# A change to a kernel

A Trainium2 kernel in raw Bass. Each change is traced through the code before it is run; then its result is given, and at the end why.

## The inputs

From the reference program:

~~~python
kernel_name = 'mk_adaln_d1_jaxref_r8_784c1a'
~~~

The reference program's inputs, by name, type and shape:

~~~text
L0_attn_x: float32 [4, 512, 128]
L0_attn_Wq: float32 [128, 128]
L0_attn_Wk: float32 [128, 128]
L0_attn_Wv: float32 [128, 128]
L0_attn_Wg: float32 [128, 128]
L0_attn_Wo: float32 [128, 128]
L0_attn_gn_w: float32 [128]
L0_attn_gn_b: float32 [128]
L0_ffn_W1: float32 [8, 128, 256]
L0_ffn_b1: float32 [8, 256]
L0_ffn_W3: float32 [8, 128, 256]
L0_ffn_b3: float32 [8, 256]
L0_ffn_W2: float32 [8, 256, 128]
L0_ffn_b2: float32 [8, 128]
L0_ffn_Wg: float32 [128, 8]
L0_ffn_bg: float32 [8]
L0_ffn_Wf: float32 [128, 128]
L0_ffn_bf: float32 [128]
L0_c: float32 [4, 128]
L0_wmod: float32 [128, 768]
~~~

## The kernel

This version passes the check below.

~~~python
from contextlib import ExitStack
import numpy as np
import concourse.bass as bass
from concourse import mybir
F32 = mybir.dt.float32
F32R = mybir.dt.float32r
ALU = mybir.AluOpType
ACT = mybir.ActivationFunctionType
AX = mybir.AxisListType
P = 128
NB = 4
S = 512
C = S // P
D = 128
H = 16
DH = D // H
NE = 8
HID = 256
KB = HID // P
EPS = 1e-5
TOPK = 2
U = NE * KB
WK, WKR, WQ, WQR, WG, WV = range(6)
SA, CA, SB, CB = range(4)
GA, GB = range(2)
def shape_constants():
    inv_freq = (np.float32(1.0) / np.float32(10000.0) ** (np.arange(0, DH, 2, dtype=np.float32) / np.float32(DH))).astype(np.float32)
    freqs = np.arange(S, dtype=np.float32)[:, None] * inv_freq[None, :]
    emb = np.concatenate([freqs, freqs], axis=-1).astype(np.float64)
    sign = np.where(np.arange(DH) < DH // 2, -1.0, 1.0)
    cos = np.tile(np.cos(emb).T, (H, 1)).astype(np.float32)
    sin = np.tile((np.sin(emb) * sign).T, (H, 1)).astype(np.float32)
    gamma = np.repeat(1.0 - 2.0 ** (-5.0 - np.arange(H)), DH)[:, None].astype(np.float32)
    scale = DH ** -0.5
    row_head, row_dim = np.divmod(np.arange(D), DH)
    gather = np.zeros((D, DH, D))
    for dv in range(DH):
        same = row_head[:, None] == row_head[None, :]
        gather[:, dv, :] = same * ((row_dim[None, :] == dv) - 1.0 / DH) * scale
    mean = (row_head[:, None] == np.arange(H)[None, :]) / DH
    ident = np.eye(P)
    later = np.tile((np.arange(NE)[None, :] > np.arange(NE)[:, None]).reshape(1, -1), (P, 1))
    parts = [ident, cos, sin, mean, gamma, later, gather.reshape(D, -1)]
    return np.ascontiguousarray(np.concatenate(parts, axis=1), dtype=np.float32)
CONST_WIDTHS = [P, S, S, H, 1, NE * NE, DH * D]
CONST_AT = [sum(CONST_WIDTHS[:i]) for i in range(len(CONST_WIDTHS) + 1)]
def build(nc, x, w_att, wo_t, gn, w1, b1_t, w3, b3_t, w2, b2, wg, bg, wf, bf, c_t, wmod, consts, out):
    with ExitStack() as ctx:
        def sb(name, *shape, dt=F32):
            return ctx.enter_context(nc.sbuf_tensor(name, [P, *shape], dt))
        def sem(name):
            return ctx.enter_context(nc.semaphore(name))
        cst = sb("cst", CONST_AT[-1])
        ident, cos, sin, mean16, gamma, later, gather = [cst[:, a:b] for a, b in zip(CONST_AT, CONST_AT[1:])]
        gather = gather.rearrange("p (v d) -> p v d", v=DH)
        later = later.rearrange("p (i j) -> p i j", i=NE)
        wat = sb("wat", 6, D)
        wat_hi = sb("wat_hi", 6, D, dt=F32R)
        wat_lo = sb("wat_lo", 6, D, dt=F32R)
        wv_hi = sb("wv_hi", DH, H, DH, dt=F32R)
        wv_lo = sb("wv_lo", DH, H, DH, dt=F32R)
        wo_sb = sb("wo_sb", D)
        gn_sb = sb("gn_sb", 2)
        w13 = sb("w13", 2, NE, HID)
        w13_hi = sb("w13_hi", 2, NE, HID, dt=F32R)
        w13_lo = sb("w13_lo", 2, NE, HID, dt=F32R)
        b13 = sb("b13", 2, U)
        w2_sb = sb("w2_sb", U, D)
        b2_sb = sb("b2_sb", D)
        wg_sb = sb("wg_sb", NE)
        bg_bc = sb("bg_bc", NE)
        wf_sb = sb("wf_sb", D)
        bf_bc = sb("bf_bc", D)
        ct_sb = sb("ct_sb", NB)
        wmod_sb = sb("wmod_sb", 6, D)
        sct = sb("sct", NB)
        sc_bc = sb("sc_bc", NB, P)
        mod = sb("mod", 4, NB)
        gmod = sb("gmod", 2, NB, D)
        gb_bf = sb("gb_bf", NB, D)
        eps = sb("eps", 1)
        xs = sb("xs", NB, C, D)
        stats = sb("stats", 2, 2, C, 6)
        mv = sb("mv", 2, 2, C, 2)
        sd = sb("sd", 2, 2, C)
        rstd = sb("rstd", 2, 2, C)
        xn = sb("xn", 2, C, D)
        h_t = sb("h_t", S)
        h_hi = sb("h_hi", 2, S, dt=F32R)
        h_lo = sb("h_lo", 2, S, dt=F32R)
        rope = sb("rope", 4, S)
        khat = sb("khat", 2, S)
        qhat = sb("qhat", 2, S)
        gate = sb("gate", 2, S)
        kv = sb("kv", 2, S)
        state = sb("state", 3, S)
        qs = sb("qs", 3, S)
        o_sb = sb("o_sb", S)
        o_sq = sb("o_sq", S)
        gsd = sb("gsd", C * H)
        grs = sb("grs", C * H)
        grs_bc = sb("grs_bc", C, D)
        z1 = sb("z1", S)
        z3 = sb("z3", S)
        att = sb("att", C, D)
        x2 = sb("x2", 2, C, D)
        x2f = sb("x2f", 2, C, D)
        h2_t = sb("h2_t", S)
        h2_hi = sb("h2_hi", 2, S, dt=F32R)
        h2_lo = sb("h2_lo", 2, S, dt=F32R)
        lg = sb("lg", 3, C, NE)
        lmax = sb("lmax", C)
        lsum = sb("lsum", C)
        lrec = sb("lrec", C)
        prob = sb("prob", 2, C, NE)
        cmp = sb("cmp", 5, C, NE, NE)
        rank = sb("rank", C, NE)
        gw = sb("gw", 2, C, NE)
        gw_t = sb("gw_t", S)
        stage = w13[:].rearrange("p w e h -> p (w e h)").rearrange("p (n s) -> p n s", s=S)
        h1b, hu, hs = stage[:, 0:2], stage[:, 2:4], stage[:, 4:8]
        yg = sb("yg", 2, C, D)
        acc = sb("acc", 2, C, D)
        mix_t = sb("mix_t", S)
        ffg = sb("ffg", C, D)
        g_raw, g_sign, g_abs = acc[:], yg[:], x2f[:]
        ps = ctx.enter_context(nc.psum_tensor("ps", [P, 8, S], F32))
        H1, H3, Y, O, V, M = [ps[:, 0, :], ps[:, 1, :]], [ps[:, 2, :], ps[:, 3, :]], ps[:, 4, :], ps[:, 5, :], ps[:, 6, :], ps[:, 7, :]
        def tiled(ap):
            return ap.rearrange("p (c d) -> p c d", c=C)
        def tile(ap, c):
            return ap[:, c * P:(c + 1) * P]
        def by_head(w):
            return w[:, WV].bitcast(F32).rearrange("p (h v) -> p h v", h=H).unsqueeze(3).to_broadcast([P, H, DH, DH])
        x_in = [sem(f"x_in{b}") for b in range(NB)]
        wat_in, cst_in, gather_in, mod_in, w13_in, w2_in, small_in = map(sem, ["wat_in", "cst_in", "gather_in", "mod_in", "w13_in", "w2_in", "small_in"])
        eps_set = sem("eps_set")
        sct_ready, scb_ready, mod_ps, mod_ready, gmod_ps, gmod_steps, gbbf_ready = map(sem, [
            "sct_ready", "scb_ready", "mod_ps", "mod_ready", "gmod_ps", "gmod_steps", "gbbf_ready"])
        wv_ready = sem("wv_ready")
        wat_hi_ready, wat_lo_ready, w13_hi_ready, w13_lo_ready = map(sem, ["wat_hi_ready", "wat_lo_ready", "w13_hi_ready", "w13_lo_ready"])
        ln_chain = [sem("ln1_chain"), sem("ln2_chain")]
        sd_ready = [sem("sd1_ready"), sem("sd2_ready")]
        xn_ready = [sem("xn1_ready"), sem("xn2_ready")]
        xt_ps = sem("xt_ps")
        h_ready, h_hi_ready, h_lo_ready = map(sem, ["h_ready", "h_hi_ready", "h_lo_ready"])
        k_ps, q_ps, g_ps, rope_k, rope_q, khat_ready, qhat_ready, gate_ready = map(sem, [
            "k_ps", "q_ps", "g_ps", "rope_k", "rope_q", "khat_ready", "qhat_ready", "gate_ready"])
        v_ps, kv_ready, state_ready, qs_ready, o_step = map(sem, ["v_ps", "kv_ready", "state_ready", "qs_ready", "o_step"])
        osb_ready, osq_ready, var_ps, gsd_ready, grs_ready, grsbc_ready, grst_ps = map(sem, [
            "osb_ready", "osq_ready", "var_ps", "gsd_ready", "grs_ready", "grsbc_ready", "grst_ps"])
        z1_ready, z3_ready, wo_ps, att_ready, x2_ready, x2f_ready = map(sem, [
            "z1_ready", "z3_ready", "wo_ps", "att_ready", "x2_ready", "x2f_ready"])
        x2t_ps, h2_ready, h2_hi_ready, h2_lo_ready = map(sem, ["x2t_ps", "h2_ready", "h2_hi_ready", "h2_lo_ready"])
        lg_ps, lg_steps, exp_ready, ahead_ready, gw_ready, gwt_ps, gwt_ready, b2_ps, acc_set = map(sem, [
            "lg_ps", "lg_steps", "exp_ready", "ahead_ready", "gw_ready", "gwt_ps", "gwt_ready", "b2_ps", "acc_set"])
        h1_ps, h3_ps, h1b_ready, hu_ready, hs_ready, y_ps, yg_ready, acc_step = map(sem, [
            "h1_ps", "h3_ps", "h1b_ready", "hu_ready", "hs_ready", "y_ps", "yg_ready", "acc_step"])
        mixt_ps, mixt_ready, ff_ps, ffg_ready, res_ready, stored = map(sem, [
            "mixt_ps", "mixt_ready", "ff_ps", "ffg_ready", "res_ready", "stored"])
        LN1, NRM1, HT, PK, PQ, PG, DV0 = -2, -1, 0, 1, 2, 3, 4
        SQ = DV0 + DH + 1
        VAR, RSD, RST, WO, NRM2, LN2, LOG, TOP, RANK, GWT, B2 = [SQ + i for i in (1, 2, 6, 7, 8, 9, 10, 11, 12, 13, 14)]
        BACK = [U * b - LOG for b in range(NB)]
        FRONT = [BACK[0] + RST - RSD - 1, -12, BACK[2], BACK[3]]
        MIXT, FF = U + 5, U + 6
        DOWN = 3
        SLOTS = range(FRONT[0] + LN1, NB * U + FF - U + 1)
        SPLIT = FRONT[0] + DV0 + DH + 1
        def at(g, s):
            base = FRONT if s < RST else BACK
            return base.index(g - s) if g - s in base else None
        def closing(g, s):
            b, r = divmod(g - s, U)
            return b if r == 0 and 0 <= b < NB else None
        BANK = {"H10": H1[0], "H11": H1[1], "H30": H3[0], "H31": H3[1], "Y": Y, "O": O, "V": V, "M": M}
        K_BANKS, Q_BANKS = (("H10", "H11"), ("M", "V")), (("H30", "H31"), ("M", "V"))
        AHEAD = 2
        def v_bank(b, v):
            return "Y" if b < AHEAD and v % 2 else "V"
        def each_pair(b):
            pr = prob[:, b % 2]
            return pr.unsqueeze(2).to_broadcast([P, C, NE, NE]), pr.unsqueeze(3).to_broadcast([P, C, NE, NE])
        block = ctx.enter_context(nc.Block())
        @block.sync
        def _(sp):
            sp.dma_start(xs[:, 0], x[0].rearrange("(c p) d -> p c d", p=P)).then_inc(x_in[0], 16)
            sp.dma_start(wat[:], w_att).then_inc(wat_in, 16)
            sp.dma_start(cst[:, :CONST_AT[-2]], consts[:, :CONST_AT[-2]]).then_inc(cst_in, 16)
            sp.dma_start(gather, consts[:, CONST_AT[-2]:].rearrange("p (v d) -> p v d", v=DH)).then_inc(gather_in, 16)
            for dst, src in enumerate((w1, w3)):
                sp.dma_start(w13[:, dst], src.rearrange("e d h -> d e h")).then_inc(w13_in, 16)
            for b in range(1, NB):
                sp.dma_start(xs[:, b], x[b].rearrange("(c p) d -> p c d", p=P)).then_inc(x_in[b], 16)
            sp.dma_start(wo_sb[:], wo_t).then_inc(small_in, 16)
            sp.dma_start(gn_sb[:], gn).then_inc(small_in, 16)
            sp.dma_start(wg_sb[:], wg).then_inc(small_in, 16)
            sp.dma_start(bg_bc[:], bg.to_broadcast([P, NE])).then_inc(small_in, 16)
            sp.dma_start(b2_sb[0:NE, :], b2).then_inc(small_in, 16)
            sp.dma_start(wf_sb[:], wf).then_inc(small_in, 16)
            sp.dma_start(bf_bc[:], bf.to_broadcast([P, D])).then_inc(small_in, 16)
            sp.dma_start(b13[:, 0], b1_t).then_inc(small_in, 16)
            sp.dma_start(b13[:, 1], b3_t).then_inc(small_in, 16)
            sp.dma_start(w2_sb[:], w2.rearrange("e (k p) d -> p (e k) d", p=P)).then_inc(w2_in, 16)
            for b in range(NB):
                sp.wait_ge(res_ready, b + 1)
                sp.dma_start(out[b].rearrange("(c p) d -> p c d", p=P), x2f[:, b % 2]).then_inc(stored, 16)
            sp.wait_ge(stored, 16 * NB)
        SMALL = 9 * 16
        LG = 9
        LNC = 2 * C + 1
        @block.tensor
        def _(pe):
            reader = {}
            def take(bank):
                if bank in reader:
                    pe.wait_ge(*reader.pop(bank))
            def split3(dst, w_hi, w_lo, m_hi, m_lo):
                nc.tensor.matmul(dst, w_hi, m_hi, start=True, stop=False)
                nc.tensor.matmul(dst, w_hi, m_lo, start=False, stop=False)
                return nc.tensor.matmul(dst, w_lo, m_hi, start=False, stop=True)
            pe.wait_ge(mod_in, 32)
            pe.wait_ge(sct_ready, 1)
            for i, j in ((SA, 0), (CA, 1), (SB, 3), (CB, 4)):
                mm = nc.tensor.matmul(M[:, i * NB:(i + 1) * NB], wmod_sb[:, j, :], sct[:], start=True, stop=True)
            mm.then_inc(mod_ps, 1)
            reader["M"] = (mod_ready, 2)
            def project(bank, w, b):
                return split3(bank, wat_hi[:, w], wat_lo[:, w], h_hi[:, b % 2], h_lo[:, b % 2])
            for g in SLOTS:
                if (b := at(g, HT)) is not None:
                    if b == 0:
                        pe.wait_ge(cst_in, 16)
                    pe.wait_ge(xn_ready[0], C * (b + 1))
                    take("M")
                    for c in range(C):
                        mm = nc.tensor.transpose(tile(M, c), xn[:, 0, c, :], ident)
                    mm.then_inc(xt_ps, 1)
                    reader["M"] = (h_ready, b + 1)
                    if b == 0:
                        pe.wait_ge(scb_ready, 1)
                        for bank, j in ((O, 2), (V, 5)):
                            for row in range(NB):
                                mm = nc.tensor.matmul(tile(bank, row), sc_bc[:, row, :], wmod_sb[:, j, :], start=True, stop=True)
                            mm.then_inc(gmod_ps, 1)
                        reader["O"] = (gmod_steps, 1)
                        reader["V"] = (gmod_steps, 2)
                for step, names, weights, done, read in ((PK, K_BANKS, (WK, WKR), k_ps, rope_k), (PQ, Q_BANKS, (WQ, WQR), q_ps, rope_q)):
                    if (b := at(g, step)) is not None:
                        if b == 0 and step == PK:
                            pe.wait_ge(wat_hi_ready, 1)
                            pe.wait_ge(wat_lo_ready, 1)
                        pe.wait_ge(h_hi_ready, b + 1)
                        pe.wait_ge(h_lo_ready, b + 1)
                        for i in range(2):
                            name = names[b >= AHEAD][i]
                            take(name)
                            project(BANK[name], weights[i], b).then_inc(done, 1)
                            reader[name] = (read, 2 * b + 1 + i)
                if (b := at(g, VAR)) is not None:
                    pe.wait_ge(osq_ready, b + 1)
                    take("M")
                    for c in range(C):
                        mm = nc.tensor.matmul(M[:, c * H:(c + 1) * H], tile(o_sq, c), mean16, start=True, stop=True)
                    mm.then_inc(var_ps, 1)
                    reader["M"] = (gsd_ready, b + 1)
                if (b := at(g, RST)) is not None:
                    pe.wait_ge(grsbc_ready, b + 1)
                    take("M")
                    for c in range(C):
                        mm = nc.tensor.transpose(tile(M, c), grs_bc[:, c, :], ident)
                    mm.then_inc(grst_ps, 1)
                    reader["M"] = (z1_ready, b + 1)
                if (b := at(g, WO)) is not None:
                    if b == 0:
                        pe.wait_ge(small_in, SMALL)
                    pe.wait_ge(z3_ready, b + 1)
                    take("M")
                    for c in range(C):
                        mm = nc.tensor.matmul(tile(M, c), tile(z3, c), wo_sb[:], start=True, stop=True)
                    mm.then_inc(wo_ps, 1)
                    reader["M"] = (att_ready, b + 1)
                if (b := at(g, LN2)) is not None:
                    pe.wait_ge(xn_ready[1], C * (b + 1))
                    take("M")
                    for c in range(C):
                        mm = nc.tensor.transpose(tile(M, c), xn[:, 1, c, :], ident)
                    mm.then_inc(x2t_ps, 1)
                    reader["M"] = (h2_ready, b + 1)
                if (b := at(g, LOG)) is not None:
                    pe.wait_ge(h2_ready, b + 1)
                    take("M")
                    for c in range(C):
                        mm = nc.tensor.matmul(M[:, c * NE:(c + 1) * NE], tile(h2_t, c), wg_sb[:], start=True, stop=True)
                    mm.then_inc(lg_ps, 1)
                    reader["M"] = (lg_steps, LG * b + 1)
                if (b := at(g, GWT)) is not None:
                    pe.wait_ge(gw_ready, b + 1)
                    take("M")
                    for c in range(C):
                        mm = nc.tensor.transpose(tile(M[0:NE], c), gw[:, b % 2, c, :], ident)
                    mm.then_inc(gwt_ps, 1)
                    reader["M"] = (gwt_ready, b + 1)
                if (b := at(g, B2)) is not None:
                    pe.wait_ge(gwt_ready, b + 1)
                    take("M")
                    for c in range(C):
                        mm = nc.tensor.matmul(tile(M, c), tile(gw_t[0:NE], c), b2_sb[0:NE, :], start=True, stop=True)
                    mm.then_inc(b2_ps, 1)
                    reader["M"] = (acc_set, b + 1)
                if (b := closing(g, MIXT)) is not None:
                    pe.wait_ge(acc_step, NE * (b + 1))
                    take("M")
                    for c in range(C):
                        mm = nc.tensor.transpose(tile(M, c), acc[:, b % 2, c, :], ident)
                    mm.then_inc(mixt_ps, 1)
                    reader["M"] = (mixt_ready, b + 1)
                if (b := closing(g, FF)) is not None:
                    pe.wait_ge(mixt_ready, b + 1)
                    take("M")
                    for c in range(C):
                        mm = nc.tensor.matmul(tile(M, c), tile(mix_t, c), wf_sb[:], start=True, stop=True)
                    mm.then_inc(ff_ps, 1)
                    reader["M"] = (ffg_ready, b + 1)
                if (b := at(g, PG)) is not None:
                    take("V")
                    project(V, WG, b).then_inc(g_ps, 1)
                    reader["V"] = (gate_ready, b + 1)
                for v in range(DH + 2):
                    if (b := at(g, DV0 + v)) is not None:
                        if v < DH:
                            name = v_bank(b, v)
                            take(name)
                            rep = [w[:, v].rearrange("p h d -> p (h d)") for w in (wv_hi, wv_lo)]
                            if b == 0 and v == 0:
                                pe.wait_ge(wv_ready, 2)
                            split3(BANK[name], rep[0], rep[1], h_hi[:, b % 2], h_lo[:, b % 2]).then_inc(v_ps, 1)
                            reader[name] = (kv_ready, DH * b + v + 1)
                        if v >= 2:
                            if v == 2:
                                take("O")
                            if b == 0 and v == 2:
                                pe.wait_ge(gather_in, 16)
                            n = DH * b + v - 2
                            pe.wait_ge(qs_ready, n + 1)
                            nc.tensor.matmul(O, gather[:, v - 2, :], qs[:, n % 3], start=(v == 2), stop=(v == DH + 1)).then_inc(o_step, 1)
                            if v == DH + 1:
                                reader["O"] = (osb_ready, b + 1)
                if 0 <= g < NB * U:
                    b, u = divmod(g, U)
                    e, k = divmod(u, KB)
                    if u == 0:
                        pe.wait_ge(h2_lo_ready, b + 1)
                        pe.wait_ge(h2_hi_ready, b + 1)
                    if g == 0:
                        pe.wait_ge(w13_hi_ready, NE)
                        pe.wait_ge(w13_lo_ready, NE)
                    if g < 2:
                        take(f"H1{g}")
                    else:
                        pe.wait_ge(h1b_ready, g - 1)
                    hid = slice(k * P, (k + 1) * P)
                    split3(H1[g % 2], w13_hi[:, 0, e, hid], w13_lo[:, 0, e, hid], h2_hi[:, b % 2], h2_lo[:, b % 2]).then_inc(h1_ps, 1)
                    if g < 2:
                        take(f"H3{g}")
                    else:
                        pe.wait_ge(hu_ready, g - 1)
                    split3(H3[g % 2], w13_hi[:, 1, e, hid], w13_lo[:, 1, e, hid], h2_hi[:, b % 2], h2_lo[:, b % 2]).then_inc(h3_ps, 1)
                if g >= DOWN and (g - DOWN) % KB == 0 and (ex := (g - DOWN) // KB) < NB * NE:
                    pe.wait_ge(hs_ready, KB * ex + KB)
                    if ex == 0:
                        pe.wait_ge(w2_in, 16)
                        take("Y")
                    else:
                        pe.wait_ge(yg_ready, ex)
                    for c in range(C):
                        for k in range(KB):
                            mm = nc.tensor.matmul(tile(Y, c), tile(hs[:, (KB * ex + k) % 4], c), w2_sb[:, (ex % NE) * KB + k, :],
                                                  start=(k == 0), stop=(k == KB - 1))
                    mm.then_inc(y_ps, 1)
        @block.vector
        def _(dve):
            def over(ap):
                return ap.unsqueeze(2).to_broadcast([P, C, NE])
            def token_stats(src, b, which):
                chain, st, mo = ln_chain[which], stats[:, b % 2, which], mv[:, b % 2, which]
                for c in range(C):
                    nc.vector.bn_stats(st[:, c, :], src[:, c, :]).then_inc(chain, 1)
                for c in range(C):
                    dve.wait_ge(chain, LNC * b + c + 1)
                    nc.vector.bn_aggr(mo[:, c, :], st[:, c, :]).then_inc(chain, 1)
            def normalise(src, b, which):
                chain, mo, r = ln_chain[which], mv[:, b % 2, which], rstd[:, b % 2, which]
                dve.wait_ge(sd_ready[which], b + 1)
                nc.vector.reciprocal(r, sd[:, b % 2, which]).then_inc(chain, 1)
                dve.wait_ge(chain, LNC * (b + 1))
                for c in range(C):
                    nc.vector.tensor_scalar(xn[:, which, c, :], src[:, c, :], mo[:, c, 0:1], r[:, c:c + 1],
                                            ALU.subtract, ALU.mult).then_inc(xn_ready[which], 1)
            nc.vector.memset(eps[:], EPS).then_inc(eps_set, 1)
            for g in SLOTS:
                if 1 <= g < NB * U + 1:
                    n = g - 1
                    if n == 0:
                        dve.wait_ge(small_in, SMALL)
                    dve.wait_ge(h3_ps, n + 1)
                    dve.wait_ge(h1b_ready, n + 1)
                    if n >= 2:
                        dve.wait_ge(hs_ready, n - 1)
                    nc.vector.scalar_tensor_tensor(hu[:, n % 2], H3[n % 2], b13[:, 1, n % U:n % U + 1], h1b[:, n % 2],
                                                   ALU.add, ALU.mult).then_inc(hu_ready, 1)
                if g > DOWN and (g - DOWN - 1) % KB == 0 and (ex := (g - DOWN - 1) // KB) < NB * NE:
                    b, e = divmod(ex, NE)
                    dve.wait_ge(y_ps, ex + 1)
                    if e == 0:
                        dve.wait_ge(gw_ready, b + 1)
                    if ex >= 2:
                        dve.wait_ge(acc_step, ex - 1)
                    nc.vector.tensor_tensor(yg[:, ex % 2], tiled(Y), gw[:, b % 2, :, e:e + 1].to_broadcast([P, C, D]), ALU.mult).then_inc(yg_ready, 1)
                if (b := at(g, HT)) is not None:
                    if b == 0:
                        dve.wait_ge(mod_ps, 1)
                        m_ps = M[:, 0:4 * NB].rearrange("p (i b) -> p i b", i=4)
                        nc.vector.tensor_scalar(mod[:, 0::2], m_ps[:, 0::2], 0.0, None, ALU.add).then_inc(mod_ready, 1)
                        nc.vector.tensor_scalar(mod[:, 1::2], m_ps[:, 1::2], 1.0, None, ALU.add).then_inc(mod_ready, 1)
                        dve.wait_ge(mod_ready, 2)
                    dve.wait_ge(xt_ps, b + 1)
                    nc.vector.tensor_scalar(h_t[:], M, mod[:, CA, b:b + 1], mod[:, SA, b:b + 1], ALU.mult, ALU.add).then_inc(h_ready, 1)
                    dve.wait_ge(h_ready, b + 1)
                    if b >= 2:
                        dve.wait_ge(v_ps, DH * (b - 1))
                    nc.vector.tensor_copy(h_hi[:, b % 2], h_t[:]).then_inc(h_hi_ready, 1)
                    dve.wait_ge(h_hi_ready, b + 1)
                    nc.vector.tensor_tensor(h_lo[:, b % 2], h_t[:], h_hi[:, b % 2].bitcast(F32), ALU.subtract).then_inc(h_lo_ready, 1)
                    if b == 0:
                        dve.wait_ge(wat_hi_ready, 1)
                        nc.vector.tensor_tensor(wat_lo[:], wat[:], wat_hi[:].bitcast(F32), ALU.subtract).then_inc(wat_lo_ready, 1)
                        dve.wait_ge(gmod_ps, 2)
                        for j, bank in enumerate((O, V)):
                            nc.vector.tensor_copy(g_raw[:, j], tiled(bank)).then_inc(gmod_steps, 1)
                for step, names, done, read, used, part in ((PK, K_BANKS, k_ps, rope_k, khat_ready, 0), (PQ, Q_BANKS, q_ps, rope_q, qhat_ready, 2)):
                    if (b := at(g, step)) is not None:
                        if b == 0:
                            dve.wait_ge(cst_in, 16)
                        if b >= 1:
                            dve.wait_ge(used, b)
                        for i, tab in enumerate((cos, sin)):
                            dve.wait_ge(done, 2 * b + i + 1)
                            nc.vector.tensor_tensor(rope[:, part + i], BANK[names[b >= AHEAD][i]], tab, ALU.mult).then_inc(read, 1)
                if at(g, PG) == 0:
                    dve.wait_ge(gmod_steps, 2)
                    nc.vector.tensor_scalar(g_sign, g_raw, 0.0, 2.0, ALU.is_ge, ALU.mult).then_inc(gmod_steps, 1)
                    dve.wait_ge(gmod_steps, 3)
                    nc.vector.tensor_scalar(g_sign, g_sign, -1.0, None, ALU.add).then_inc(gmod_steps, 1)
                if at(g, VAR) == 0:
                    dve.wait_ge(gmod_steps, 4)
                    nc.vector.tensor_tensor(g_abs, g_sign, g_raw, ALU.mult).then_inc(gmod_steps, 1)
                    dve.wait_ge(gmod_steps, 5)
                    nc.vector.scalar_tensor_tensor(gmod[:], g_abs, 0.25, g_sign, ALU.max, ALU.mult).then_inc(gmod_steps, 1)
                    dve.wait_ge(small_in, SMALL)
                if (b := at(g, RST)) is not None:
                    dve.wait_ge(grst_ps, b + 1)
                    dve.wait_ge(osb_ready, b + 1)
                    nc.vector.tensor_tensor(z1[:], M, o_sb[:], ALU.mult).then_inc(z1_ready, 1)
                    dve.wait_ge(z1_ready, b + 1)
                    dve.wait_ge(gate_ready, b + 1)
                    if b >= 1:
                        dve.wait_ge(wo_ps, b)
                    nc.vector.scalar_tensor_tensor(z3[:], z1[:], gn_sb[:, 1:2], gate[:, b % 2], ALU.add, ALU.mult).then_inc(z3_ready, 1)
                if (b := at(g, WO)) is not None:
                    dve.wait_ge(wo_ps, b + 1)
                    dve.wait_ge(gmod_steps, 6)
                    nc.vector.tensor_tensor(att[:], tiled(M), gmod[:, GA, b:b + 1, :].to_broadcast([P, C, D]), ALU.mult).then_inc(att_ready, 1)
                    dve.wait_ge(att_ready, b + 1)
                    if b >= 2:
                        dve.wait_ge(x2f_ready, b - 1)
                    nc.vector.tensor_tensor(x2[:, b % 2], att[:], xs[:, b], ALU.add).then_inc(x2_ready, 1)
                    dve.wait_ge(x2_ready, b + 1)
                    token_stats(x2[:, b % 2], b, 1)
                if (b := at(g, LN2)) is not None:
                    dve.wait_ge(x2t_ps, b + 1)
                    if b >= 1:
                        dve.wait_ge(lg_ps, b)
                    nc.vector.tensor_scalar(h2_t[:], M, mod[:, CB, b:b + 1], mod[:, SB, b:b + 1], ALU.mult, ALU.add).then_inc(h2_ready, 1)
                    dve.wait_ge(h2_ready, b + 1)
                    if b >= 2:
                        dve.wait_ge(h3_ps, U * (b - 1))
                    nc.vector.tensor_copy(h2_hi[:, b % 2], h2_t[:]).then_inc(h2_hi_ready, 1)
                    dve.wait_ge(h2_hi_ready, b + 1)
                    nc.vector.tensor_tensor(h2_lo[:, b % 2], h2_t[:], h2_hi[:, b % 2].bitcast(F32), ALU.subtract).then_inc(h2_lo_ready, 1)
                if (b := at(g, LOG)) is not None:
                    k = LG * b
                    dve.wait_ge(lg_ps, b + 1)
                    nc.vector.tensor_tensor(lg[:, 0], M[:, 0:C * NE].rearrange("p (c e) -> p c e", c=C),
                                            bg_bc[:].unsqueeze(1).to_broadcast([P, C, NE]), ALU.add).then_inc(lg_steps, 1)
                    dve.wait_ge(lg_steps, k + 1)
                    nc.vector.tensor_reduce(lmax[:], lg[:, 0], AX.X, ALU.max).then_inc(lg_steps, 1)
                    dve.wait_ge(lg_steps, k + 2)
                    nc.vector.tensor_tensor(lg[:, 1], lg[:, 0], over(lmax[:]), ALU.subtract).then_inc(lg_steps, 1)
                if (b := at(g, B2)) is not None:
                    dve.wait_ge(b2_ps, b + 1)
                    if b >= 2:
                        dve.wait_ge(mixt_ps, b - 1)
                    nc.vector.tensor_copy(acc[:, b % 2], tiled(M)).then_inc(acc_set, 1)
                if (b := closing(g, FF)) is not None:
                    dve.wait_ge(ff_ps, b + 1)
                    nc.vector.tensor_tensor(ffg[:], tiled(M), gmod[:, GB, b:b + 1, :].to_broadcast([P, C, D]), ALU.mult).then_inc(ffg_ready, 1)
                    dve.wait_ge(ffg_ready, b + 1)
                    dve.wait_ge(x2f_ready, b + 1)
                    nc.vector.tensor_tensor(x2f[:, b % 2], ffg[:], x2f[:, b % 2], ALU.add).then_inc(res_ready, 1)
                for v in range(DH):
                    if (b := at(g, DV0 + v)) is not None:
                        n = DH * b + v
                        dve.wait_ge(v_ps, n + 1)
                        if v == 0:
                            dve.wait_ge(khat_ready, b + 1)
                        if n >= 2:
                            dve.wait_ge(state_ready, n - 1)
                        nc.vector.tensor_tensor(kv[:, n % 2], BANK[v_bank(b, v)], khat[:, b % 2], ALU.mult).then_inc(kv_ready, 1)
                        dve.wait_ge(kv_ready, n + 1)
                        if n >= 3:
                            dve.wait_ge(qs_ready, n - 2)
                        nc.vector.tensor_tensor_scan(state[:, n % 3], gamma.to_broadcast([P, S]), kv[:, n % 2], 0.0,
                                                     ALU.mult, ALU.add).then_inc(state_ready, 1)
                if (b := at(g, LN1)) is not None:
                    dve.wait_ge(x_in[b], 16)
                    token_stats(xs[:, b], b, 0)
                if (b := at(g, NRM1)) is not None:
                    if b >= 1:
                        dve.wait_ge(xt_ps, b)
                    normalise(xs[:, b], b, 0)
                if (b := at(g, RSD)) is not None:
                    dve.wait_ge(gsd_ready, b + 1)
                    nc.vector.reciprocal(grs[:], gsd[:]).then_inc(grs_ready, 1)
                    dve.wait_ge(grs_ready, b + 1)
                    if b >= 1:
                        dve.wait_ge(grst_ps, b)
                    nc.vector.tensor_copy(grs_bc[:].rearrange("p c (h d) -> p (c h) d", d=DH),
                                          grs[:].unsqueeze(2).to_broadcast([P, C * H, DH])).then_inc(grsbc_ready, 1)
                if (b := at(g, NRM2)) is not None:
                    if b >= 1:
                        dve.wait_ge(x2t_ps, b)
                    normalise(x2[:, b % 2], b, 1)
                if (b := at(g, TOP)) is not None:
                    k = LG * b
                    dve.wait_ge(exp_ready, b + 1)
                    nc.vector.tensor_reduce(lsum[:], lg[:, 2], AX.X, ALU.add).then_inc(lg_steps, 1)
                    dve.wait_ge(lg_steps, k + 4)
                    nc.vector.reciprocal(lrec[:], lsum[:]).then_inc(lg_steps, 1)
                    dve.wait_ge(lg_steps, k + 5)
                    nc.vector.tensor_tensor(prob[:, b % 2], lg[:, 2], over(lrec[:]), ALU.mult).then_inc(lg_steps, 1)
                    dve.wait_ge(lg_steps, k + 6)
                    if b >= 1:
                        dve.wait_ge(ahead_ready, 2 * b)
                    nc.vector.tensor_tensor(cmp[:, 0], *each_pair(b), ALU.is_equal).then_inc(lg_steps, 1)
                    nc.vector.tensor_tensor(cmp[:, 1], *each_pair(b), ALU.is_gt).then_inc(lg_steps, 1)
                if (b := at(g, RANK)) is not None:
                    k = LG * b
                    dve.wait_ge(ahead_ready, 2 * b + 2)
                    nc.vector.tensor_reduce(rank[:], cmp[:, 3], AX.X, ALU.add).then_inc(lg_steps, 1)
                    dve.wait_ge(lg_steps, k + 9)
                    if b >= 2:
                        dve.wait_ge(yg_ready, NE * (b - 1))
                    nc.vector.scalar_tensor_tensor(gw[:, b % 2], rank[:], float(TOPK), prob[:, b % 2], ALU.is_lt, ALU.mult).then_inc(gw_ready, 1)
        @block.scalar
        def _(act):
            act.dma_start(ct_sb[:], c_t).then_inc(mod_in, 16)
            act.dma_start(wmod_sb[:], wmod.rearrange("p (j d) -> p j d", d=D)).then_inc(mod_in, 16)
            act.wait_ge(mod_in, 32)
            nc.scalar.activation(sct[:], ct_sb[:], ACT.Silu).then_inc(sct_ready, 1)
            act.wait_ge(sct_ready, 1)
            nc.scalar.activation(sc_bc[:], sct[:].unsqueeze(2).to_broadcast([P, NB, P]), ACT.Copy).then_inc(scb_ready, 1)
            def deviation(b, which):
                act.wait_ge(ln_chain[which], LNC * b + 2 * C)
                nc.scalar.activation(sd[:, b % 2, which], mv[:, b % 2, which, :, 1], ACT.Sqrt, bias=eps[:]).then_inc(sd_ready[which], 1)
            for g in SLOTS:
                if (b := at(g, NRM1)) is not None:
                    if b == 0:
                        act.wait_ge(eps_set, 1)
                    deviation(b, 0)
                if (b := at(g, NRM2)) is not None:
                    deviation(b, 1)
                if (b := at(g, TOP)) is not None:
                    act.wait_ge(lg_steps, LG * b + 3)
                    nc.scalar.activation(lg[:, 2], lg[:, 1], ACT.Exp).then_inc(exp_ready, 1)
                if 1 <= g < NB * U + 1:
                    n = g - 1
                    if n == 0:
                        act.wait_ge(small_in, SMALL)
                    act.wait_ge(h1_ps, n + 1)
                    if n >= 2:
                        act.wait_ge(hu_ready, n - 1)
                    nc.scalar.activation(h1b[:, n % 2], H1[n % 2], ACT.Identity, bias=b13[:, 0, n % U:n % U + 1]).then_inc(h1b_ready, 1)
                if 2 <= g < NB * U + 2:
                    n = g - 2
                    act.wait_ge(hu_ready, n + 1)
                    if n >= 4:
                        act.wait_ge(y_ps, (n - 4) // KB + 1)
                    nc.scalar.activation(hs[:, n % 4], hu[:, n % 2], ACT.Silu).then_inc(hs_ready, 1)
                if g == FRONT[0] + HT:
                    act.wait_ge(wat_in, 16)
                    nc.scalar.activation(wat_hi[:], wat[:], ACT.Copy).then_inc(wat_hi_ready, 1)
                    act.wait_ge(wat_hi_ready, 1)
                    nc.scalar.activation(wv_hi[:].rearrange("p v h k -> p h v k"), by_head(wat_hi), ACT.Copy).then_inc(wv_ready, 1)
                if g in range(SPLIT, SPLIT + NE):
                    e = g - SPLIT
                    if e == 0:
                        act.wait_ge(w13_in, 32)
                    nc.scalar.activation(w13_hi[:, :, e], w13[:, :, e], ACT.Copy).then_inc(w13_hi_ready, 1)
                if (b := at(g, PG)) is not None:
                    act.wait_ge(g_ps, b + 1)
                    if b >= 2:
                        act.wait_ge(z3_ready, b - 1)
                    nc.scalar.activation(gate[:, b % 2], V, ACT.Silu).then_inc(gate_ready, 1)
                if (b := at(g, SQ)) is not None:
                    if b == 0:
                        act.wait_ge(small_in, SMALL)
                    act.wait_ge(o_step, DH * (b + 1))
                    if b >= 1:
                        act.wait_ge(z1_ready, b)
                        act.wait_ge(var_ps, b)
                    nc.scalar.activation(o_sq[:], O, ACT.Square).then_inc(osq_ready, 1)
                    nc.scalar.activation(o_sb[:], O, ACT.Copy, scale=gn_sb[:, 0:1]).then_inc(osb_ready, 1)
                if (b := at(g, VAR)) is not None:
                    act.wait_ge(var_ps, b + 1)
                    if b >= 1:
                        act.wait_ge(grs_ready, b)
                    nc.scalar.activation(gsd[:], M[:, 0:C * H], ACT.Sqrt, bias=eps[:]).then_inc(gsd_ready, 1)
                if (b := at(g, GWT)) is not None:
                    act.wait_ge(gwt_ps, b + 1)
                    if b >= 1:
                        act.wait_ge(b2_ps, b)
                    nc.scalar.activation(gw_t[0:NE], M[0:NE], ACT.Copy).then_inc(gwt_ready, 1)
                if (b := closing(g, MIXT)) is not None:
                    act.wait_ge(mixt_ps, b + 1)
                    if b >= 1:
                        act.wait_ge(ff_ps, b)
                    nc.scalar.activation(mix_t[:], M, ACT.Copy).then_inc(mixt_ready, 1)
        @block.gpsimd
        def _(pool):
            for g in SLOTS:
                if (b := at(g, PK)) is not None:
                    pool.wait_ge(rope_k, 2 * b + 2)
                    if b >= 2:
                        pool.wait_ge(kv_ready, DH * (b - 1))
                    nc.gpsimd.tensor_tensor(khat[:, b % 2], rope[:, 0], rope[:, 1], ALU.add).then_inc(khat_ready, 1)
                if g == FRONT[0] + PK:
                    pool.wait_ge(wat_lo_ready, 1)
                    nc.gpsimd.tensor_scalar(wv_lo[:].rearrange("p v h k -> p h v k"), by_head(wat_lo), 1.0, 0.0, ALU.mult, ALU.add).then_inc(wv_ready, 1)
                if (b := at(g, PQ)) is not None:
                    pool.wait_ge(rope_q, 2 * b + 2)
                    nc.gpsimd.tensor_tensor(qhat[:, b % 2], rope[:, 2], rope[:, 3], ALU.add).then_inc(qhat_ready, 1)
                for v in range(1, DH + 1):
                    if (b := at(g, DV0 + v)) is not None:
                        n = DH * b + v - 1
                        pool.wait_ge(state_ready, n + 1)
                        if v == 1:
                            pool.wait_ge(qhat_ready, b + 1)
                        if n >= 3:
                            pool.wait_ge(o_step, n - 2)
                        nc.gpsimd.tensor_tensor(qs[:, n % 3], state[:, n % 3], qhat[:, b % 2], ALU.mult).then_inc(qs_ready, 1)
                if g in range(SPLIT, SPLIT + NE):
                    e = g - SPLIT
                    pool.wait_ge(w13_hi_ready, e + 1)
                    nc.gpsimd.tensor_tensor(w13_lo[:, :, e], w13[:, :, e], w13_hi[:, :, e].bitcast(F32), ALU.subtract).then_inc(w13_lo_ready, 1)
                if (b := at(g, NRM2)) is not None:
                    if b == 0:
                        pool.wait_ge(small_in, SMALL)
                        pool.wait_ge(gmod_steps, 6)
                        nc.gpsimd.tensor_tensor(gb_bf[:], gmod[:, GB], bf_bc[:].unsqueeze(1).to_broadcast([P, NB, D]), ALU.mult).then_inc(gbbf_ready, 1)
                        pool.wait_ge(gbbf_ready, 1)
                    pool.wait_ge(x2_ready, b + 1)
                    if b >= 2:
                        pool.wait_ge(stored, 16 * (b - 1))
                    nc.gpsimd.tensor_tensor(x2f[:, b % 2], x2[:, b % 2], gb_bf[:, b:b + 1, :].to_broadcast([P, C, D]), ALU.add).then_inc(x2f_ready, 1)
                if (b := at(g, TOP)) is not None:
                    pool.wait_ge(lg_steps, LG * b + 7)
                    if b >= 1:
                        pool.wait_ge(lg_steps, LG * b)
                    nc.gpsimd.tensor_tensor(cmp[:, 2], cmp[:, 0], later.unsqueeze(1).to_broadcast([P, C, NE, NE]), ALU.mult).then_inc(ahead_ready, 1)
                    pool.wait_ge(ahead_ready, 2 * b + 1)
                    pool.wait_ge(lg_steps, LG * b + 8)
                    nc.gpsimd.tensor_tensor(cmp[:, 3], cmp[:, 2], cmp[:, 1], ALU.add).then_inc(ahead_ready, 1)
                if g > DOWN and (g - DOWN - 1) % KB == 0 and (ex := (g - DOWN - 1) // KB) < NB * NE:
                    b = ex // NE
                    pool.wait_ge(yg_ready, ex + 1)
                    if ex % NE == 0:
                        pool.wait_ge(acc_set, b + 1)
                    else:
                        pool.wait_ge(acc_step, ex)
                    nc.gpsimd.tensor_tensor(acc[:, b % 2], acc[:, b % 2], yg[:, ex % 2], ALU.add).then_inc(acc_step, 1)
def kernel(**inputs):
    import concourse.bacc as bacc
    from concourse.bass_utils import run_bass_kernel_spmd
    a = {k.replace("L0_", ""): np.asarray(v) for k, v in inputs.items()}
    def turned(w):
        return w.reshape(D, H, 2, DH // 2)[:, :, ::-1].reshape(D, D)
    wq, wk = a["attn_Wq"].T, a["attn_Wk"].T
    arrays = {
        "x": a["attn_x"],
        "w_att": np.stack([wk, turned(wk), wq, turned(wq), a["attn_Wg"].T, a["attn_Wv"].T], axis=1),
        "wo_t": a["attn_Wo"].T,
        "gn": np.stack([a["attn_gn_w"], a["attn_gn_b"]], axis=1),
        "w1": a["ffn_W1"], "b1_t": a["ffn_b1"].reshape(U, P).T,
        "w3": a["ffn_W3"], "b3_t": a["ffn_b3"].reshape(U, P).T,
        "w2": a["ffn_W2"], "b2": a["ffn_b2"],
        "wg": a["ffn_Wg"], "bg": a["ffn_bg"].reshape(1, NE),
        "wf": a["ffn_Wf"], "bf": a["ffn_bf"].reshape(1, D),
        "c_t": a["c"].T, "wmod": a["wmod"],
        "consts": shape_constants(),
    }
    arrays = {k: np.ascontiguousarray(v) for k, v in arrays.items()}
    nc = bacc.Bacc("TRN2", target_bir_lowering=False, num_devices=1)
    args = [nc.dram_tensor(k, v.shape, mybir.dt.from_np(v.dtype), kind="ExternalInput").ap() for k, v in arrays.items()]
    args.append(nc.dram_tensor("out", (NB, S, D), F32, kind="ExternalOutput").ap())
    build(nc, *args)
    r = run_bass_kernel_spmd(nc, [arrays], core_ids=[0])
    return r.results[0]["out"]
~~~

## The check

Each version is built for the chip and then run in the instruction-level simulator with its race detector on. The run must end, and the outputs must be finite and agree with the reference within bounds. A version can fail by a data race, a semaphore race, a deadlock, NaN or inf, wrong values, a read of memory that it has not written, or a refusal by the build. The simulator fills memory that was never written with NaN and refuses most reads of bytes that still belong to an earlier tile. The race detector takes semaphore waits and drains, with what follows from them, as order. Queue order serves between TensorE's matmuls and transposes, except in the row-tile case below; on another engine it does not order a compute instruction's write after an earlier compute instruction's read, whatever the distance. It also counts as data races, when nothing orders them, two engines on one PSUM bank and 32-partition quadrant, reads included; two matmuls from different row tiles of one tiling mode into one bank and quadrant; and two Pool instructions in which different Q7 cores both read or both write the same 16 partitions, the cores being counted from each operand's start partition. A wait on an engine's compute instruction covers its earlier compute instructions. Most reads of SBUF or PSUM bytes last written under another tensor's name are refused, padding included.

## Change 1, to the kernel above

~~~diff
--- before.py
+++ after.py
@@ -162,7 +162,7 @@
         SQ = DV0 + DH + 1
         VAR, RSD, RST, WO, NRM2, LN2, LOG, TOP, RANK, GWT, B2 = [SQ + i for i in (1, 2, 6, 7, 8, 9, 10, 11, 12, 13, 14)]
         BACK = [U * b - LOG for b in range(NB)]
-        FRONT = [BACK[0] + RST - RSD - 1, -12, BACK[2], BACK[3]]
+        FRONT = [BACK[0] + RST - RSD - 1, -14, BACK[2], BACK[3]]
         MIXT, FF = U + 5, U + 6
         DOWN = 3
         SLOTS = range(FRONT[0] + LN1, NB * U + FF - U + 1)
~~~

### Trace

1. The diff has one hunk: `FRONT[1]` goes from -12 to -14. No buffer, shape or operand changes. Every stage of b=1 below RST (LN1, NRM1, HT, PK, PQ, PG, the DV steps, SQ, VAR, RSD) is issued two slots earlier on all engines. It touches banks H10 to H31, Y, V, O, M and the semaphores of those stages, chiefly `v_ps`, `kv_ready`, `state_ready`, `qs_ready`, `o_step`.

2. Slot numbers. DH=8, DV0=4, SQ=13, VAR=14, RSD=15, RST=19, LOG=23, U=16. BACK = [-23, -7, 9, 25]; FRONT[0] = -23+19-15-1 = -20. For b=0: LN1 -22, NRM1 -21, HT -20, PK -19, PQ -18, PG -17, DV v=0..9 at -16..-7, SQ -7. For b=1 after the change: LN1 -16, NRM1 -15, HT -14, PK -13, PQ -12, PG -11, DV v=0..9 at -10..-1, SQ -1, VAR 0, RSD 1. RST for b=1 stays at 12. SLOTS starts at -22 still, so no stage falls outside it.

3. Early stages of b=1: do any stall? LN1 at -16 waits only `x_in[1]`. NRM1 at -15 waits `xt_ps` 1, raised at -20. HT at -14: PE waits `xn_ready[0]` 8, issued by DVE in slot -15, and `take("M")` needs `h_ready` 1. DVE rewrites `h_t` after `xt_ps` 2, which follows `xn_ready[0]` 8, later on DVE than the b=0 split that read `h_t`; the wait covers that read. PK at -13 uses H10/H11 (b < AHEAD), with readers `rope_k` 1 and 2 already met. DVE's `used` wait is `khat_ready` 1, raised by Pool in slot -19. PQ is alike. None stalls.

4. PG of b=1 at -11. PE runs `take("V")`; V's last writer is b=0 v=4 at -12, with reader (`kv_ready`, 5). DVE produces that in slot -12 after `v_ps` 5. The gate matmul follows, reader V becomes (`gate_ready`, 2), and ACT's `PG` branch meets it. Later in the slot v=5 of b=0 goes to Y, making `v_ps` 6. Closed.

5. Where do the DV ranges of the two batches meet? Before the change b=1 v=0 fell at -8, beside b=0 v=8, where `if v < DH` makes no projection. So projections came in the order n=0..7, then 8. Now b=1 v=0 falls at -10, beside b=0 v=6. The loop `for v in range(DH + 2)` visits v=0 (b=1, n=8) before v=6 (b=0, n=6). Issue order becomes n = 5, 8, 6, 9, 7, 10.

6. Does a count-based wait survive that order? DVE in slot -10 reaches v=0 first, with n = 8*1+0 = 8 and `dve.wait_ge(v_ps, n + 1)`: `v_ps` must be 9. Six projections of b=0 have been done, so `kv_ready` stands at 6 when DVE arrives.

7. PE in slot -10: v=0, b=1. `v_bank(1, 0)` is "V" as v is even; `take` waits `gate_ready` 2, met. The projection brings `v_ps` to 7 and sets `reader["V"] = (kv_ready, 9)`. The o_step steps need v >= 2, so nothing else belongs to v=0. Next v=6, b=0: `v_bank(0, 6)` is "V" again, so `take` emits `pe.wait_ge(kv_ready, 9)`.

8. The two waits face each other. PE holds at `kv_ready` >= 9 with `v_ps` at 7, and all further `v_ps` increments stand behind that wait in PE's stream. DVE holds at `v_ps` >= 9 with `kv_ready` at 6; DVE alone raises `kv_ready`. Could another engine supply either count? `v_ps` is incremented only by the `split3(...)` in this loop, and `kv_ready` only by the DVE multiply. Neither can move.

9. Does something fail sooner? DVE's n=0..5 multiplies wait `v_ps` 1..6, each matching its own projection in the old order, and the scans and Pool's qs steps follow n in order. The PE gather of v=5 at -11 waits `qs_ready` 4, raised by Pool at -12, v=4. Buffers of b=1 use the b % 2 = 1 half of `h_hi`, `khat`, `gate`, `qhat`, apart from b=0's. ACT's `w13_hi` work begins at SPLIT = -7, and the `gmod` steps through g_abs resume at -6, both after the stall. Operands are unchanged, so the build has nothing new to refuse.

10. Ranking: the interleaved order would also mismatch counts and rotate `state` and `qs` wrongly, but those points lie behind the stall. The circular wait in slot -10 is certain on every schedule. The forecast is a deadlock: PE on `kv_ready` 9, DVE on `v_ps` 9, before any output is stored.

Verdict before the run: it deadlocks (chance of passing: 2 in 100).

### Result

The version deadlocked.

~~~text
DeadlockException: Deadlock detected!
simulate(): machine quiescent with 51 timeline(s) still parked — deadlock:
  core 0 I-1595: parked on SemWait { wait: SyncWait { sync_type: semaphore, id: 142, ant_name: Some("v_ps"), wait_mode: sem_ge_imm, wait_value: Some(9), wait_reg: None }, receive_overhead_ns: 11 }
  core 0 I-195: parked on SemWait { wait: SyncWait { sync_type: semaphore, id: 143, ant_name: Some("kv_ready"), wait_mode: sem_ge_imm, wait_value: Some(9), wait_reg: None }, receive_overhead_ns: 29 }
  core 0 
~~~

## Trying a fix

Steps 5 to 8 found it: I-1595's `v_ps` 9 and I-195's `kv_ready` 9 come from n=8 overtaking n=6. Only the DV steps need ordered counts and one O bank, so they and SQ to RSD need base -12; earlier stages keep -14.

~~~diff
--- before.py
+++ after.py
@@ -164,4 +164,5 @@
         BACK = [U * b - LOG for b in range(NB)]
         FRONT = [BACK[0] + RST - RSD - 1, -14, BACK[2], BACK[3]]
+        MID = [FRONT[0], -12, BACK[2], BACK[3]]
         MIXT, FF = U + 5, U + 6
         DOWN = 3
@@ -169,5 +170,5 @@
         SPLIT = FRONT[0] + DV0 + DH + 1
         def at(g, s):
-            base = FRONT if s < RST else BACK
+            base = FRONT if s < DV0 else MID if s < RST else BACK
             return base.index(g - s) if g - s in base else None
         def closing(g, s):
~~~

Batch 1's DV steps start at -8 again, so projections run n=0..7, then 8, and O is handed over after batch 0's last gather. LN1 to PG stay two slots earlier. The new risk is PG at -11 on V, but `kv_ready` 5 guards its write and `gate_ready` 2 guards v=6 at -10. The early halves of `h_hi`, `khat`, `qhat` and `gate` are fresh, so a pass is likely. Chance of passing: 94 in 100.

The patched version passed the check.

The pass confirms that ascending DV counts end the stall and that LN1 to PG can start two slots earlier; the patched version was not run on a chip. The patch cures the fault, but gives up the earlier DV to RSD stages of b=1. The try's "Only the DV steps need ordered counts" is false: `k_ps` and `q_ps` waits also count cumulatively, but their counts still ascend with b at -14.

## Why change 1 failed

The deciding rule comes from the code: cumulative counts assume that n ascends on both engines, while the loops over `v` visit the lower `v`, hence the later batch, first in a shared slot.

With `-12`, b=1 `v=0` met b=0 `v=8`, which has no projection, so n stayed in order. The chip would hang too: the Trainium skill's page on debugging hangs names unsatisfiable semaphore waits as a cause.

The trace in hindsight. The forecast was right, and steps 5 to 8 decided it. Step 9 is false where it says of the `w13_hi` work and the `gmod` steps "both after the stall"; the `gmod` half holds, since DVE is held. ACT is not held in slot -10; its split at -7 stands before `SQ`, whose `o_step` 8 wait is the one it cannot pass, so the first `w13_hi` copy needs neither stuck count. Step 3's "waits only `x_in[1]`" leaves out the waits of `token_stats` on `ln_chain`, which DVE's own earlier instructions meet. Neither point touches the outcome. Step 10's mismatch in `state` and `qs` was not reached; the patched version lacks it, since its n ascends.

To carry over. When a batch's start slot moves so that two batches' steps share slots, list the issue order of n in the shared slots and compare it with every wait on a cumulative count such as `n + 1`.
